# A change to a kernel

A Trainium2 kernel in Tile. Each change is traced through the code before it is run; then its result is given, and at the end why.

## The reference

~~~python
import numpy as np
import jax
import jax.numpy as jnp
def _softmax(x, axis=-1):
    return jax.nn.softmax(x, axis=axis)
def _gelu(x):
    return jax.nn.gelu(x, approximate=True)
def _silu(x):
    return jax.nn.silu(x)
def _sigmoid(x):
    return jax.nn.sigmoid(x)
def _layernorm(x, axis=-1, eps=1e-05):
    m = jnp.mean(x, axis=axis, keepdims=True)
    v = jnp.var(x, axis=axis, keepdims=True)
    return (x - m) / jnp.sqrt(v + eps)
def _scatter_add(tgt, idx, src, axis=0):
    return tgt.at[idx].add(src)
def _segment_sum(src, seg, n):
    return jax.ops.segment_sum(src, seg, n)
kernel_name = 'mk_xattn_seq_d1_seqx_r2_da25b8'
def setup_inputs(seed: int=0):
    np.random.seed(seed)
    _w = jnp.asarray
    def _rec_inputs():
        import jax
        import jax.numpy as jnp
        _rk = jax.random.key(seed)
        x = -0.0002928 + 1 * jax.random.normal(jax.random.fold_in(_rk, 1), (4, 2048, 512), jnp.float32)
        _lenS = 2048 - jax.random.randint(jax.random.fold_in(_rk, 7), (4,), 0, max(1, 2048 // 4) + 1, jnp.int32)
        _lenS2 = 77 - jax.random.randint(jax.random.fold_in(_rk, 8), (4,), 0, max(1, 77 // 4) + 1, jnp.int32)
        _ctx_1024P = jax.random.normal(jax.random.fold_in(_rk, 11), (4, 16, 512), jnp.float32)
        _ctx_1024c = jax.random.dirichlet(jax.random.fold_in(_rk, 511), 0.3 * jnp.ones((16,), jnp.float32), (4, 77))
        _ctx_1024t = jnp.einsum('bsk,bkd->bsd', _ctx_1024c, _ctx_1024P)
        _ctx_1024t = _ctx_1024t * jax.lax.rsqrt(jnp.mean(jnp.square(_ctx_1024t)) + 1e-12) * 0.953939
        ctx_1024 = -1.39393e-06 + 0.999914 * (_ctx_1024t + 0.3 * jax.random.normal(jax.random.fold_in(_rk, 611), (4, 77, 512), jnp.float32))
        _validS = jnp.arange(2048)[None, :] < _lenS[:, None]
        _validS2 = jnp.arange(77)[None, :] < _lenS2[:, None]
        _causal = jnp.tril(jnp.ones((2048, 2048), dtype=bool))
        mask_BxSxS2_bk1 = jnp.broadcast_to(_validS2[:, None, :], (4, 2048, 77))
        return (x, ctx_1024, mask_BxSxS2_bk1)
    x, ctx_1024, mask_BxSxS2_bk1 = _rec_inputs()
    def _L0_xattn_setup():
        import jax, jax.numpy as jnp
        import numpy as np
        B, S, D, H = (2, 1024, 512, 16)
        HD = D // H
        EPS = 1e-05
        key = jax.random.key(seed)
        ks = jax.random.split(key, 9)
        q = jax.random.normal(ks[0], (B, S, D), dtype=jnp.float32)
        k = jax.random.normal(ks[1], (B, S, D), dtype=jnp.float32)
        v = jax.random.normal(ks[2], (B, S, D), dtype=jnp.float32)
        sc = 1.0 / np.sqrt(D)
        wq = jax.random.normal(ks[3], (D, D), dtype=jnp.float32) * sc
        wk = jax.random.normal(ks[4], (D, D), dtype=jnp.float32) * sc
        wv = jax.random.normal(ks[5], (D, D), dtype=jnp.float32) * sc
        wo = jax.random.normal(ks[6], (D, D), dtype=jnp.float32) * sc
        gamma = jnp.ones((D,), dtype=jnp.float32)
        beta = jnp.zeros((D,), dtype=jnp.float32)
        causal = ~jnp.tril(jnp.ones((S, S), dtype=bool))
        mask = jnp.broadcast_to(causal, (B, S, S))
        return {'q': q, 'k': k, 'v': v, 'wq': wq, 'wk': wk, 'wv': wv, 'wo': wo, 'gamma': gamma, 'beta': beta, 'mask': mask}
    _L0_xattn_all = _L0_xattn_setup()
    _L0_xattn_in = {k: v for k, v in _L0_xattn_all.items() if k in ('wq', 'wk', 'wv', 'wo', 'gamma', 'beta')}
    del _L0_xattn_all
    return {'x': x, 'ctx_1024': ctx_1024, 'mask_BxSxS2_bk1': mask_BxSxS2_bk1, 'L0_xattn_wq': _L0_xattn_in['wq'], 'L0_xattn_wk': _L0_xattn_in['wk'], 'L0_xattn_wv': _L0_xattn_in['wv'], 'L0_xattn_wo': _L0_xattn_in['wo'], 'L0_xattn_gamma': _L0_xattn_in['gamma'], 'L0_xattn_beta': _L0_xattn_in['beta']}
def reference(x, ctx_1024, mask_BxSxS2_bk1, L0_xattn_wq, L0_xattn_wk, L0_xattn_wv, L0_xattn_wo, L0_xattn_gamma, L0_xattn_beta):
    import jax
    import jax.numpy as jnp
    def _L0_xattn_ref(q, k, v, wq, wk, wv, wo, gamma, beta, mask):
        import jax, jax.numpy as jnp
        import numpy as np
        B, S, D, H = (2, 1024, 512, 16)
        HD = D // H
        EPS = 1e-05
        Bq, Lq, _ = q.shape
        Lk = k.shape[1]
        qs = (q @ wq).reshape(Bq, Lq, H, HD).transpose(0, 2, 1, 3)
        ks_ = (k @ wk).reshape(Bq, Lk, H, HD).transpose(0, 2, 1, 3)
        vs = (v @ wv).reshape(Bq, Lk, H, HD).transpose(0, 2, 1, 3)
        scores = jnp.einsum('bhqd,bhkd->bhqk', qs, ks_) / jnp.sqrt(jnp.float32(HD))
        scores = jnp.where(mask[:, None, :, :], -jnp.inf, scores)
        attn_w = jax.nn.softmax(scores, axis=-1)
        attn = jnp.einsum('bhqk,bhkd->bhqd', attn_w, vs)
        attn = attn.transpose(0, 2, 1, 3).reshape(Bq, Lq, H * HD)
        out = attn @ wo + q
        mu = jnp.mean(out, axis=-1, keepdims=True)
        var = jnp.mean((out - mu) ** 2, axis=-1, keepdims=True)
        return (out - mu) / jnp.sqrt(var + EPS) * gamma + beta
    x = _L0_xattn_ref(x, ctx_1024, ctx_1024, L0_xattn_wq, L0_xattn_wk, L0_xattn_wv, L0_xattn_wo, L0_xattn_gamma, L0_xattn_beta, mask_BxSxS2_bk1)
    return x
_drawn_inputs = setup_inputs
def setup_inputs(seed=0):
    import zlib
    import numpy as np
    out = dict(_drawn_inputs(seed))
    spreads = {'L0_xattn_gamma': (1.0, 0.2), 'L0_xattn_beta': (0.0, 0.1)}
    factors = {}
    for name, (base, spread) in spreads.items():
        noise = np.random.default_rng([zlib.crc32(name.encode()), seed]).standard_normal(out[name].shape)
        drawn = base * np.exp(spread * noise) if base else spread * noise
        out[name] = jnp.asarray(drawn.astype(out[name].dtype))
    for name, factor in factors.items():
        out[name] = (out[name] * factor).astype(out[name].dtype)
    return out
~~~

## The kernel

This version passes the check below.

~~~python
import contextlib
from contextlib import ExitStack
import concourse.bass as bass
import concourse.tile as tile
from concourse import mybir
from concourse._compat import with_exitstack
F32 = mybir.dt.float32
F32R = mybir.dt.float32r
BF16 = mybir.dt.bfloat16
U8 = mybir.dt.uint8
AF = mybir.ActivationFunctionType
ALU = mybir.AluOpType
AX = mybir.AxisListType
PSUM = bass.MemoryType.PSUM
P = 128
D = 512
H = 16
HD = 32
NK = 77
TAIL_K = 19
NK2 = NK + TAIL_K
NP = H // 2
PW = 160
GH = 4
NG = H // GH
HEADS = [GH * g + j for j in range(GH) for g in range(NG)]
NC_D = D // P
BLK = 256
GRP = 2 * BLK
MASKED = -3.0e38
CEIL = 2.9e38
EPS = 1.0e-5
WARM = 8
NPB = 3
KSCALE = 1.0 / HD**0.5
LATE = 48
CUT = 27
JOIN = 6
HALVES = [slice(0, D // 2), slice(D // 2, D)]
PAIR = """
k-7 q4 S T1.30 D b-3.0 a-3.1 T0.1 b-3.1 T0.3 T1.11 i4 e0.1 T1.10 j4 T1.31 T0.2 O-6 g5 e1.11 O-5 L e0.3 f-7 T0.0 t-1
e0.2 T1.14 Q5 +-6 T1.3 +-5 x-4 e0.0 r0 B T1.1 e1.15 n0 Q6 x-3 s-6 e1.10 e1.1 w-7 e1.14 V-2 e1.3 s-5 q5 k-8 f-8 P-1
t0 w-8 r1 a-2.0 n1
"""
JOINT = """ a24.1 b24.0 b24.1 """
ORDER = """
S54 T54.3 i31 e54.3 T54.0 O49 q58 e54.0 k47 T54.2 T54.1 +49 t53 S55 T55.0 T55.1 Q59 f47 x50 x52 T55.3 e54.2 T55.2
e54.1 j31 r54 n54 O48 q59 s49 P26.9s +48 S56 e55.0 P26.4s e55.2 e55.1 e55.3 T56.1 T56.0 P26.6g P26.0s V25 T56.2 x51
r55 a25.0 a25.1 t54 e56.1 S57 e56.2 T56.3 T57.2 Q62 P26.2g P26.8s n55 e56.3 T57.1 Q60 t55 u49 b25.0 e56.0 P26.3g Q63
e57.1 p49 e57.2 T57.3 T57.0 r56 w47 s48 b25.1 P26.5s x59 e57.3 x53 S58 P26.10s P26.7g P27.7g q62 e57.0 k46 n56 q60
P27.0s q63 u48 p48 T58.1 T58.2 P26.1s P27.1s P26.11s T58.3 e58.1 r57 t56 P27.11s n57 Q61 P27.6s f46 e58.2 T58.0 V26
q61 a26.1 t57 a26.0 x55 f48 e58.0 S59 P27.2s T59.2 P27.5s e58.3 T59.3 e59.3 P27.3s P28.4g P27.8s T59.0 O51 b26.0
P28.11g T59.1 P27.9s +51 P28.6g r58 e59.2 P28.5g O50 P27.10s b26.1 s51 e59.1 P27.4s n58 S60 Y0 u51 +50 P28.0s x57
e59.0 P28.7g P28.10s V27 T60.0 T60.1 a27.0 T60.2 a27.1 T60.3 e60.1 r59 t58 w46 P28.3s P28.9s S61 n59 O52 P28.1s
e60.3 b27.0 s50 T61.0 T61.3 t59 f49 u50 e61.0 e61.3 T61.2 b27.1 T61.1 O53 P28.8s P29.1g P29.9g e61.2 O54 S62 +52
e61.1 +53 s52 x54 r61 P28.2s V28 +54 P29.7g e60.2 x62 T62.1 T62.2 O55 p50 n61 e60.0 T62.3 x56 P29.4s r60 n60 T62.0
t61 v51 M0 P29.8s a28.0 a28.1 b28.1 b28.0 f50 t60 +55 O57 e62.2 P29.6s e62.1 P29.5s P29.10s +57 P30.6g P29.3s
P29.11s k51 P29.2s P29.0s P30.10s P30.1s e62.0 e62.3 u52 v52 S63 V29 P30.2s T63.0 P30.9s P30.5g s53 P30.7g P30.11a
s55 T63.1 r62 a29.1 P30.4s T63.3 P30.0s e63.0 P30.3s n62 b29.1 T63.2 O56 a29.0 b29.0 e63.1 I54 u53 e63.3 P30.8s s57
h63.0 y55 t62 +56 f51 O59 u55 e63.2 x58 O58 x60 k52 m63.0 y54 V30 h63.1 m63.1 I56 U62.7s U62.6s +59 J56 a30.1 u56
U62.4s U62.8s R63.0 U62.9s x61 U62.11s s59 y57 a30.0 u57 +58 u59 b30.1 b30.0 U62.5s z57 R63.1 y53 J54 R63.3 U62.1s
U62.0a R63.2 w48 E63.0a f52 w51 s58 U62.10s O60 U62.3s +60 w50 O61 U62.2a w52 y58 X63 M1 z53 E63.1a v56 v59 s60 z55
+61 y60 E63.2a u54 W62 u58 k56 E63.3a w49 w57 u60 z54 k59 c62 w54 I61 J61 W63 f56 z58 c63 d62 y61 w53 z60 w55 u61
f59 O62 w56 d63 z61 +62 s62 y62 w58 w61 w59 O63 u62 s63 z62 w60 y63 u63 w62 z63 w63
"""
@with_exitstack
def xattn_layernorm(
    ctx: ExitStack,
    tc: tile.TileContext,
    x: bass.AP,
    xT: bass.AP,
    xT0: bass.AP,
    ctxT: bass.AP,
    mask: bass.AP,
    wq: bass.AP,
    wk: bass.AP,
    wv: bass.AP,
    wo: bass.AP,
    gamma: bass.AP,
    beta: bass.AP,
    out: bass.AP,
):
    nc = tc.nc
    NB = mask.shape[0]
    TPB = mask.shape[2]
    NT = NB * TPB
    NBLK = NT // 2
    ctx.enter_context(tc.manual_schedule())
    const = ctx.enter_context(tc.tile_pool(name="const", bufs=1))
    sb = ctx.enter_context(tc.tile_pool(name="sb", bufs=2))
    ps = ctx.enter_context(tc.tile_pool(name="ps", bufs=8, space=PSUM))
    ring, kept, rows, summed = [], set(), {}, set()
    held = {}
    def bank(name):
        while len(ring) % 8 in kept:
            ring.append(ring[-8])
        ring.append(ring[-8] if kept else ps.tile([P, 512], F32, tag="mm", name=name))
        return ring[-1]
    def keep(k):
        rows[k] = bank(f"row_{k}")
        kept.add((len(ring) - 1) % 8)
        nc.scalar.copy(rows[k], (gam, bet)[k])
    const.tile([P, 96], F32, name="pad")
    wqh = const.tile([P, NC_D, D], F32R, name="wqh")
    wql = const.tile([P, NC_D, D], F32R, name="wql")
    woh = const.tile([P, NC_D, D], F32R, name="woh")
    wol = const.tile([P, NC_D, D], F32R, name="wol")
    kct = const.tile([P, NG, NB, NK2], F32, name="kct")
    vsb = const.tile([NK2, NB, D], F32, name="vsb")
    gam = const.tile([P, D], F32, name="gam")
    bet = const.tile([P, D], F32, name="bet")
    small = const.tile([P, 128], F32, name="small")
    ident = const.tile([P, D // 2], F32, name="ident")
    warm = ident.bitcast(BF16)
    ident = ident[:, :P]
    unit = ident.bitcast(F32R)
    mhalf, mneg, gates, meps = small[:, 0:2], small[:, 2:4], small[:, 4:5], small[:, 5:7]
    mcol = small[:, None, 7:8]
    last_st = small[:, 8:20].rearrange("p (n s) -> p n s", n=2)
    pbuf = [const.tile([P, NP, PW], F32, name=f"pbuf{i}") for i in range(NPB)]
    vm = small[:NK2, 64:128].rearrange("p (a r) -> p a r", a=2)
    stage_a = sb.tile([P, 2, NC_D, D], F32, tag="PT", name="stage_a")
    stage_b = sb.tile([P, 2, NC_D, D], F32, tag="PT", name="stage_b")
    ctx_f = sb.tile([P, NC_D, NB, NK2], F32, tag="B0", bufs=1, name="ctx_f")
    ctx_h = sb.tile([P, NC_D, NB, P], F32R, tag="B1", bufs=1, name="ctx_h")
    wvh = [sb.tile([P, D], F32R, tag="o", bufs=8, name=f"wvh{c}") for c in range(NC_D)]
    wv2 = [sb.tile([P, 2, D], F32R, tag=t, name=f"wvl{t}") for t in ("AH", "AL")]
    wvl = [wv2[c // 2][:, c % 2] for c in range(NC_D)]
    ctx_2 = [sb.tile([P, 2, NB, P], F32R, tag=t, name=f"ctx_l{t}") for t in ("AH", "AL")]
    ctx_s = [[ctx_h[:, c], ctx_2[c // 2][:, c % 2]] for c in range(NC_D)]
    def wview(w, c):
        return w[c * P : (c + 1) * P, :]
    def split(hi, lo, src):
        nc.scalar.copy(hi, src)
        nc.vector.tensor_tensor(lo, src, hi.bitcast(F32), ALU.subtract)
    def slot(h):
        g, j = divmod(h, GH)
        return 2 * (NG * (j // 2) + g) + j % 2
    def keys_of(h):
        return slice(TAIL_K, NK2) if h % 2 == 0 else slice(0, NK)
    fx, gx, qd, qp, bat, pts = {}, {}, {}, {}, {}, {}
    scs, nmax, sums, bts, at, pas = {}, {}, {}, {}, {}, {}
    od, pos, mvs, rns, vd, ris, ends, flips = {}, {}, {}, {}, {}, {}, {}, {}
    def load_xT(g, c):
        fx[g, c] = sb.tile([P, 2, GRP], F32, tag="xtf", name=f"xtf_{g}_{c}")
        nc.sync.dma_start(fx[g, c], xT[g, :, c : c + 2])
    def cast_xT(g, c):
        if g not in gx:
            gx[g] = [sb.tile([P, NC_D, GRP], F32R, tag=t, name=f"{t}_{g}") for t in ("xth", "xtl")]
        nc.scalar.copy(gx[g][0][:, c : c + 2], fx[g, c])
    def split_xT(g, c):
        h, l = (a[:, c : c + 2] for a in gx[g])
        nc.gpsimd.tensor_tensor(l, fx.pop((g, c)), h.bitcast(F32), ALU.subtract)
    def q_rows(pq, m, g, rs):
        h, l = gx[g]
        n = 0
        for c in range(NC_D):
            for w, r in ((wqh, h), (wqh, l), (wql, h)):
                wc = w[:, c, m * P : (m + 1) * P]
                if n == 6 and m % 2 and g > JOIN // 4 + 1:
                    for cols in HALVES:
                        nc.tensor.matmul(pq[:, cols], wc, r[:, c, cols], start=False, stop=False)
                else:
                    nc.tensor.matmul(pq, wc, r[:, c, rs], start=(n == 0), stop=(n == 11))
                n += 1
    def q_visit(g, m):
        if g not in qd:
            qd[g] = sb.tile([P, NG, GRP], F32, tag="q", name=f"q_{g}")
        pq = qp[g, m] = bank(f"pq_{g}_{m}")
        if g:
            q_rows(pq, m, g, slice(0, GRP))
        else:
            for i in range(2):
                q_rows(pq[:, i * BLK : (i + 1) * BLK], m + i, 0, slice(BLK, GRP))
    def q_evac(g, m):
        pq = qp.pop((g, m))
        if g:
            nc.vector.tensor_copy(qd[g][:, m, :], pq)
        else:
            nc.vector.tensor_copy(qd[0][:, m : m + 2, BLK:], pq.rearrange("p (m r) -> p m r", m=2))
    def keys_part(pks, m, cs):
        for c in cs:
            n = 0
            for w, i in ((woh, 0), (woh, 1), (wol, 0)):
                nc.tensor.matmul(
                    pks[m][:, : NB * (NK + 1)],
                    w[:, c, m * P : (m + 1) * P],
                    ctx_s[c][i][:, :, : NK + 1],
                    start=(c == 0 and n == 0),
                    stop=(c == NC_D - 1 and n == 2),
                )
                n += 1
    def keys_evac(pks, m):
        for i, eng in ((m, nc.scalar), (m + 1, nc.vector)):
            pk = pks[i][:, : NB * (NK + 1)].rearrange("p (b k) -> p b k", b=NB)[:, :, :NK]
            for dst, src in ((kct[:, i, :, TAIL_K:], pk), (kct[:, i, :, :TAIL_K], pk[:, :, NK - TAIL_K :])):
                if eng is nc.scalar:
                    eng.activation(dst, src, AF.Copy, scale=KSCALE)
                else:
                    eng.tensor_scalar(dst, src, KSCALE, None, ALU.mult)
    def value_rows():
        vi = sb.tile([NK2, 2, 32], F32, tag="o", bufs=8, name="vi")
        for q0 in range(0, NK2, 32):
            for a, (z0, z1) in enumerate(((NK, NK2), (NK - TAIL_K, NK))):
                nc.vector.memset(vi[q0 : q0 + 32, a], 1.0)
                lo, hi = max(z0, q0), min(z1, q0 + 32)
                if lo < hi:
                    nc.vector.memset(vi[q0 : q0 + 32, a, lo - q0 : hi - q0], 0.0)
        nc.vector.transpose(vm, vi)
    def deal_last():
        for a in (ctx_h, *ctx_2):
            dealt = a[:, :, NB - 1, :NK2].rearrange("p c (r k) -> p c r k", k=32)
            nc.scalar.copy(a[:, :, : NB - 1, NK2:], dealt.bitcast(F32))
    def values(r):
        pv = bank(f"pv_{r}")
        n = 0
        for c in range(NC_D):
            for i, v in ((0, wvh), (0, wvl), (1, wvh)):
                nc.tensor.matmul(pv, ctx_s[c][i][:, r, :], v[c], start=(n == 0), stop=(n == 11))
                n += 1
        vd[r] = pv
    def values_evac(r):
        pv = vd.pop(r)
        for b, p0, k0, n in ((r, 0, 0, NK2), (NB - 1, NK2, 32 * r, 32)):
            src, dst = (a.rearrange("p (q a d) -> p q a d", a=2, d=HD) for a in (pv[p0 : p0 + n], vsb[k0 : k0 + n, b]))
            rows_of = vm[k0 : k0 + n, :, 0][:, None, :, None].to_broadcast((n, NP, 2, HD))
            nc.vector.tensor_tensor(dst, src, rows_of, ALU.mult)
    def load_wv():
        for c in range(NC_D):
            nc.sync.dma_start(stage_b[:, 0, c], wview(wv, c))
            nc.gpsimd.dma_start(wvh[c], wview(wv, c))
    def gate(src):
        nc.gpsimd.tensor_copy(gates, src)
    def split_wv():
        for c in range(NC_D):
            nc.vector.tensor_tensor(wvl[c], stage_b[:, 0, c], wvh[c].bitcast(F32), ALU.subtract)
    def load_wo():
        for c in range(NC_D):
            nc.sync.dma_start(stage_b[:, 1, c], wview(wo, c))
        nc.gpsimd.dma_start(woh, wo.rearrange("(c p) e -> p c e", p=P))
        nc.sync.dma_start(gam, gamma.to_broadcast((P, D)))
        nc.sync.dma_start(bet, beta.to_broadcast((P, D)))
    def split_wo(c):
        nc.gpsimd.tensor_tensor(wol[:, c], stage_b[:, 1, c], woh[:, c].bitcast(F32), ALU.subtract)
    def load_mask(b):
        m8 = sb.tile([P, TPB, NK2], U8, tag="m8", bufs=1, name=f"m8_{b}")
        nc.sync.dma_start(m8, mask[b])
        mb = sb.tile([P, TPB, NK2], BF16, tag="mb", name=f"mb_{b}")
        bat[b] = (mb, m8)
    def mask_bias(b, ts=slice(0, TPB)):
        mb, m8 = bat[b]
        nc.vector.tensor_scalar(mb[:, ts], m8[:, ts], MASKED, None, ALU.mult)
    def mask_quarter(b, i):
        mb, m8 = bat[b]
        ts = slice(i * TPB // 4, (i + 1) * TPB // 4)
        nc.vector.tensor_tensor(mb[:, ts], m8[:, ts], mcol.to_broadcast((P, TPB // 4, NK2)), ALU.mult)
    def scores(t):
        nmax[t] = sb.tile([P, H], F32, tag="nm", bufs=3, name=f"nm_{t}")
        sums[t] = sb.tile([P, H], F32, tag="sum", bufs=3, name=f"sum_{t}")
        sc = [bank(f"sc_{t}_{j}") for j in range(GH)]
        scs[t] = {(g, j): sc[j][:, g * NK : (g + 1) * NK] for g in range(NG) for j in range(GH)}
        for g in range(NG):
            for half in range(0, P, P // 2):
                for j in range(GH):
                    score(t, g, j, half, P // 2)
    def score(t, g, j, r0, n):
        q = slice(HD * j, HD * (j + 1))
        at = (t % 4) * P + r0
        nc.tensor.matmul(
            scs[t][g, j][r0 : r0 + n],
            qd[t // 4][q, g, at : at + n],
            kct[q, g, t // TPB, keys_of(j)],
            start=True,
            stop=True,
        )
    def scores_pair(b):
        for t in (2 * b, 2 * b + 1):
            nmax[t] = sb.tile([P, H], F32, tag="nm", bufs=3, name=f"nm_{t}")
            sums[t] = sb.tile([P, H], F32, tag="sum", bufs=3, name=f"sum_{t}")
            scs[t] = {}
        own = [bank(f"sc_{b}_{j}") for j in range(GH)]
        both = [bank(f"sc_{b}_{j}") for j in ("e", "f")]
        units = []
        for j in range(GH):
            mine = [(2 * b, g) for g in range(NG)] + [(2 * b + 1, g) for g in range(NG)]
            for i, (t, g) in enumerate(mine):
                bk, at = (own[j], i) if i < 6 else (both[j // 2], 2 * (j % 2) + i - 6)
                scs[t][g, j] = bk[:, at * NK : (at + 1) * NK]
            units.append(mine[6:] + mine[:6] if j % 2 == 0 else mine)
        for i in range(6):
            for half in range(0, P, P // 2):
                for j in range(GH):
                    score(*units[j][i], j, half, P // 2)
        held[b] = units
    def scores_rest(b):
        units = held.pop(b)
        for i in (6, 7):
            for js in ((0, 2), (3, 1)):
                for half in range(0, P, P // 2):
                    for j in js:
                        score(*units[j][i], j, half, P // 2)
    def maxima(t, lo, hi):
        pb = pbuf[t % NPB]
        mb = bat[t // TPB][0]
        nm = nmax[t]
        for h in HEADS[lo:hi]:
            g, j = divmod(h, GH)
            i = slot(h)
            nc.vector.tensor_tensor_reduce(
                pb[:, i // 2, (i % 2) * NK : (i % 2 + 1) * NK],
                scs[t][g, j],
                mb[:, t % TPB, keys_of(h)],
                -1.0,
                CEIL,
                ALU.add,
                ALU.min,
                accum_out=nm[:, i : i + 1],
            )
    def exps(t, lo, hi):
        pb = pbuf[t % NPB]
        for i in map(slot, HEADS[lo:hi]):
            p = pb[:, i // 2, (i % 2) * NK : (i % 2 + 1) * NK]
            nc.scalar.activation(
                p, p, AF.Exp, bias=nmax[t][:, i : i + 1], scale=-1.0, accum_out=sums[t][:, i : i + 1]
            )
    def recip(t):
        ris[t] = sb.tile([P, H], F32, tag="ri", bufs=3, name=f"ri_{t}")
        nc.vector.reciprocal(ris[t], sums[t])
    def normalise(t):
        pv = pbuf[t % NPB][:, :, : 2 * NK].rearrange("p q (a k) -> p q a k", a=2)
        rv = ris[t].rearrange("p (q a) -> p q a", a=2)[:, :, :, None]
        nc.gpsimd.tensor_tensor(pv, pv, rv.to_broadcast((P, NP, 2, NK)), ALU.mult)
    def half_view(ap, r):
        return ap[:, r * H // 2 : (r + 1) * H // 2]
    def recip_half(t, r):
        if t not in ris:
            ris[t] = sb.tile([P, H], F32, tag="ri", bufs=3, name=f"ri_{t}")
        nc.vector.reciprocal(half_view(ris[t], r), half_view(sums[t], r))
    def normalise_half(t, r):
        pv = pbuf[t % NPB][:, r * NG : (r + 1) * NG, : 2 * NK].rearrange("p q (a k) -> p q a k", a=2)
        rv = half_view(ris[t], r).rearrange("p (q a) -> p q a", a=2)[:, :, :, None]
        nc.gpsimd.tensor_tensor(pv, pv, rv.to_broadcast((P, NG, 2, NK)), ALU.mult)
    def transp(t):
        b, tt = divmod(t, 2)
        if b not in bts:
            bts[b] = sb.tile([P, 5, 2 * NP * 32], F32, tag=f"B{b % 2}", bufs=1, name=f"B_{b}")
        if b < NBLK - 1:
            bt = bts[b].rearrange("p c (q t r) -> p c q t r", q=NP, t=2)[:, :, :, tt, :]
        else:
            bt = bts[b].rearrange("p c (t q r) -> p c q t r", q=NP, t=2)[:, :, :, tt, :]
        nc.vector.transpose(
            bt.rearrange("p c q r -> p q c r"),
            pbuf[t % NPB].rearrange("p q (c r) -> p q c r", c=5),
        )
    def regroup_part(b, n, queue, cols=slice(0, 2 * NP * 32)):
        if b not in pts:
            pts[b] = sb.tile([P, 4, 2, 2 * NP * 32], F32, tag="PT", name=f"PT_{b}")
        c, i = divmod(n, 4)
        bt = bts[b][32 * i : 32 * i + 32, :, cols]
        src = bt[:, 2:3].to_broadcast((32, 2, cols.stop - cols.start)) if c == 2 else bt[:, c : c + 4 : 3]
        queue.dma_start(pts[b][32 * c : 32 * c + 32, i, :, cols], src)
    def regroup(b):
        for n in range(12):
            regroup_part(b, n, nc.sync)
    def regroup_tile(t, n, queue):
        tt = t % 2
        regroup_part(t // 2, n, queue, slice(tt * NP * 32, (tt + 1) * NP * 32))
    def flip(t, i):
        pr = flips[t, i] = bank(f"pr_{t}_{i}")
        for k in range(GH):
            q, a = divmod(GH * i + k, 2)
            nc.tensor.transpose(pr[:NK, k * P : (k + 1) * P], pbuf[t % NPB][:, q, a * NK : (a + 1) * NK], ident)
    def flipped(t):
        b, tt = divmod(t, 2)
        if b not in pts:
            pts[b] = sb.tile([P, 4, 2, 2 * NP * 32], F32, tag="PT", name=f"PT_{b}")
        return pts[b].rearrange("p i a (t x r) -> p (i a) t x r", t=2, r=P)[:NK, :, tt]
    def flip_evac(t, i, copy):
        rows_of = flips[t, i][:NK].rearrange("p (q a r) -> p q a r", q=2, a=2)
        copy(flipped(t)[:, 2 * i : 2 * i + 2], rows_of)
    def av(b):
        pt = pts[b].rearrange("p i a (q t r) -> p i a q t r", q=NP, t=2)
        for i in range(2):
            pas[b, i] = bank(f"pa_{b}_{i}")
        for g in range(NG):
            for j in range(GH):
                h = g * GH + j
                nc.tensor.matmul(
                    pas[b, g // 2][HD * j : HD * (j + 1), (g % 2) * BLK : (g % 2 + 1) * BLK],
                    vsb[:, 2 * b // TPB, HD * h : HD * (h + 1)],
                    pt[:NK2, :, h % 2, slot(h) // 2].rearrange("p i t r -> p t i r"),
                    start=True,
                    stop=True,
                )
    def av_flipped(t):
        b, tt = divmod(t, 2)
        pas[b, tt] = bank(f"pa_{b}_{tt}")
        turned = spare(NG - 1)[:NK]
        for g in range(NG):
            for j in range(GH):
                h = g * GH + j
                nc.tensor.matmul(
                    pas[b, tt][HD * j : HD * (j + 1), g * P : (g + 1) * P],
                    (turned if h % 2 else vsb[:NK, NB - 1])[:, HD * h : HD * (h + 1)],
                    flipped(t)[:, slot(h) // 2, slot(h) % 2],
                    start=True,
                    stop=True,
                )
    def av_tile(t):
        if (t, 0) in flips:
            av_flipped(t)
            return
        b, tt = divmod(t, 2)
        pt = pts[b].rearrange("p i a (t q r) -> p i a t q r", q=NP, t=2)
        pas[b, tt] = bank(f"pa_{b}_{tt}")
        for g in range(NG):
            for j in range(GH):
                h = g * GH + j
                nc.tensor.matmul(
                    pas[b, tt][HD * j : HD * (j + 1), g * P : (g + 1) * P],
                    vsb[:, t // TPB, HD * h : HD * (h + 1)],
                    pt[:NK2, :, h % 2, tt, slot(h) // 2],
                    start=True,
                    stop=True,
                )
    def at_part(b, k, i, by_tile):
        if by_tile:
            return at[b][k][:, :, i * P : (i + 1) * P], pas[b, i].rearrange("p (m r) -> p m r", m=NG)
        return at[b][k][:, 2 * i : 2 * i + 2], pas[b, i].rearrange("p (m r) -> p m r", m=2)
    def av_hi(b, i, by_tile=False):
        if b not in at:
            at[b] = [sb.tile([P, NG, BLK], F32R, tag=t, name=f"{t}_{b}") for t in ("AH", "AL")]
        nc.scalar.copy(*at_part(b, 0, i, by_tile))
    def av_lo(b, i, by_tile=False):
        hv, pv = at_part(b, 0, i, by_tile)
        nc.vector.tensor_tensor(at_part(b, 1, i, by_tile)[0], pv, hv.bitcast(F32), ALU.subtract)
    def place(t):
        if t < NT - 8:
            od[t] = sb.tile([P, D], F32, tag="o", bufs=8, name=f"o_{t}")
        elif t < NT - 4:
            if 0 not in ends:
                ends[0] = sb.tile([P, NC_D, GRP], F32R, tag="xth", name="o_end").bitcast(F32)
            od[t] = ends[0][:, t % 4]
        else:
            if t // 2 not in ends:
                ends[t // 2] = sb.tile([P, 2, GRP], F32, tag="xtf", name=f"o_end_{t}")
            od[t] = ends[t // 2][:, t % 2]
    def load_x(t):
        place(t)
        nc.sync.dma_start(od[t], x[t * P : (t + 1) * P, :])
    def resid(t):
        pos[t] = bank(f"po_{t}")
        if t < NT - 4:
            nc.tensor.matmul(pos[t], ident, od[t], start=True, stop=False)
            return
        place(t)
        for c in range(NC_D):
            for n, part in enumerate(gx[t // 4]):
                rows_t = part[:, c, t % 4 * P : (t % 4 + 1) * P]
                nc.tensor.matmul(pos[t][:, c * P : (c + 1) * P], rows_t, unit, start=(c == 0 and n == 0), stop=False)
    def o_proj(t):
        b, tt = divmod(t, 2)
        rs = slice(tt * P, tt * P + P)
        ah, al = at[b]
        first = t not in pos
        if first:
            pos[t] = bank(f"po_{t}")
        prods = [(n == 2, c, a, w) for c in range(NC_D) for n, (a, w) in enumerate(((ah, woh), (ah, wol), (al, woh)))]
        if t >= 2 * CUT:
            prods.sort(key=lambda p: p[0])
        halves = [slice(0, D)] if t < NT - 1 else HALVES
        for cols in halves:
            for n, (_, c, a, w) in enumerate(prods):
                go = first and n == 0 and cols.start == 0
                done = n == 11 and cols.stop == D
                nc.tensor.matmul(pos[t][:, cols], a[:, c, rs], w[:, c, cols], start=go, stop=done)
    def residual(t):
        nc.vector.tensor_tensor(od[t], pos.pop(t), od[t], ALU.add)
    def moments(t):
        b, tt = divmod(t, 2)
        st = sb.tile([P, 6], F32, tag="st", bufs=3, name=f"st_{t}")
        nc.vector.bn_stats(st, od[t])
        if tt == 0:
            mvs[b] = sb.tile([P, 2, 2], F32, tag="mv", bufs=3, name=f"mv_{b}")
            rns[b] = sb.tile([P, 2, 2], F32, tag="rn", bufs=3, name=f"rn_{b}")
        mv, rn = mvs[b], rns[b]
        nc.vector.bn_aggr(mv[:, tt, :], st)
        if tt == 1:
            nc.gpsimd.tensor_tensor(rn[:, 0, :], mv[:, :, 1], meps, ALU.add)
            nc.gpsimd.tensor_tensor(rn[:, 0, :], rn[:, 0, :], mhalf, ALU.pow)
            nc.gpsimd.tensor_tensor(rn[:, 1, :], mv[:, :, 0], rn[:, 0, :], ALU.mult)
            nc.gpsimd.tensor_tensor(rn[:, 1, :], rn[:, 1, :], mneg, ALU.mult)
    def scale(t):
        o = od[t]
        tt = t % 2
        rn = rns[t // 2]
        nc.scalar.activation(o, o, AF.Identity, bias=rn[:, 1, tt : tt + 1], scale=rn[:, 0, tt : tt + 1])
    def affine(t):
        o = od[t]
        nc.gpsimd.tensor_tensor(o, o, gam, ALU.mult)
        nc.gpsimd.tensor_tensor(o, o, bet, ALU.add)
    def store(t):
        nc.sync.dma_start(out[t * P : (t + 1) * P, :], od.pop(t))
    def moments_one(t):
        if t < NT - 1:
            st = sb.tile([P, 6], F32, tag="st", bufs=3, name=f"st_{t}")
            nc.vector.bn_stats(st, pos.get(t, od[t]))
        else:
            st = last_st
            for n, cols in enumerate(HALVES):
                nc.vector.bn_stats(st[:, n], pos.get(t, od[t])[:, cols])
        mvs[t, 1] = sb.tile([P, 4], F32, tag="mvt", bufs=64 - LATE, name=f"mvt_{t}")
        nc.vector.bn_aggr(mvs[t, 1][:, :2], st)
    def spare(i):
        if "spare" not in ends:
            ends["spare"] = sb.tile([P, NG, GRP], F32, tag="q", name="spare")
        return ends["spare"][:, i]
    def turn_values():
        v = spare(NG - 1)
        nc.sync.dma_start(v[:TAIL_K], vsb[NK:, NB - 1])
        nc.sync.dma_start(v[TAIL_K:NK], vsb[: NK - TAIL_K, NB - 1])
    def act_mean(t):
        mvs[t, 1] = sb.tile([P, 4], F32, tag="mvt", bufs=64 - LATE, name=f"mvt_{t}")
        nc.scalar.activation(
            spare(t % (NG - 1)), pos.get(t, od[t]), AF.Identity, scale=1.0 / D, accum_out=mvs[t, 1][:, 0:1]
        )
    def act_squares(t):
        mv = mvs[t, 1]
        nc.scalar.activation(
            spare(t % (NG - 1)), pos.get(t, od[t]), AF.Square, bias=mv[:, 0:1], scale=-1.0, accum_out=mv[:, 1:2]
        )
        summed.add(t)
    def rsqrt_one(t):
        mv = mvs[t, 1]
        if t in summed:
            nc.gpsimd.tensor_scalar(mv[:, 2:3], mv[:, 1:2], 1.0 / D, meps[:, :1], ALU.mult, ALU.add)
        else:
            nc.gpsimd.tensor_tensor(mv[:, 2:3], mv[:, 1:2], meps[:, :1], ALU.add)
        nc.gpsimd.tensor_tensor(mv[:, 2:3], mv[:, 2:3], mhalf[:, :1], ALU.pow)
    def bias_one(t):
        mv = mvs[t, 1]
        nc.gpsimd.tensor_tensor(mv[:, 3:4], mv[:, 0:1], mv[:, 2:3], ALU.mult)
        nc.gpsimd.tensor_tensor(mv[:, 3:4], mv[:, 3:4], mneg[:, :1], ALU.mult)
    def scale_one(t):
        mv = mvs[t, 1]
        nc.scalar.activation(od[t], pos.pop(t, od[t]), AF.Identity, bias=mv[:, 3:4], scale=mv[:, 2:3])
    def pool_scale(t):
        mv = mvs[t, 1]
        nc.gpsimd.tensor_scalar(od[t], od[t], mv[:, 0:1], mv[:, 2:3], ALU.subtract, ALU.mult)
    def stretch(t):
        nc.scalar.activation(od[t], od[t], AF.Identity, scale=mvs[t, 1][:, 2:3])
    def shift(t):
        nc.gpsimd.tensor_tensor(od[t], od[t], bet, ALU.add)
    def centre(t):
        row = gam if t in pos else rows.get(0, gam)
        nc.vector.scalar_tensor_tensor(od[t], pos.pop(t, od[t]), mvs[t, 1][:, 0:1], row, ALU.subtract, ALU.mult)
    def finish_last(t):
        for cols, queue in zip(HALVES, (nc.sync, nc.scalar)):
            o = od[t][:, cols]
            nc.vector.scalar_tensor_tensor(o, o, mvs[t, 1][:, 2:3], rows.get(1, bet)[:, cols], ALU.mult, ALU.add)
            queue.dma_start(out[t * P : (t + 1) * P, cols], o)
    def finish(t):
        nc.vector.scalar_tensor_tensor(od[t], od[t], mvs[t, 1][:, 2:3], rows.get(1, bet), ALU.mult, ALU.add)
    nc.gpsimd.memset(ident[:, : P // 2], 0.0)
    nc.gpsimd.memset(mhalf, -0.5)
    nc.gpsimd.memset(mneg, -1.0)
    nc.gpsimd.memset(meps, EPS)
    nc.gpsimd.memset(mcol, MASKED)
    for pb in pbuf:
        nc.gpsimd.memset(pb[:, :, 2 * NK :], 0.0)
    pw = bank("pw")
    for i in range(WARM):
        nc.tensor.matmul(pw, warm[:, :P], warm[:, None, :P].to_broadcast((P, 4, P)), start=True, stop=True)
    for i in range(18):
        nc.tensor.matmul(pw[:, :32], warm[:, :P], warm[:, :32], start=True, stop=True)
    for c in range(0, NC_D, 2):
        fx[0, c] = sb.tile([P, 2, GRP], F32, tag="xtf", name=f"xtf_0_{c}")
    gx[0] = [sb.tile([P, NC_D, GRP], F32R, tag=t, name=f"{t}_0") for t in ("xth", "xtl")]
    qd[0] = sb.tile([P, NG, GRP], F32, tag="q", name="q_0")
    x0h, x0l = (a[:, :, :BLK] for a in gx[0])
    f0 = {c: fx[0, c].rearrange("p c r -> p (c r)").rearrange("p (h c r) -> p h c r", h=2, c=2) for c in (0, 2)}
    for c in range(0, NC_D, 2):
        nc.sync.dma_start(f0[c][:, 0], xT0[0, :, c : c + 2])
        (nc.sync if c else nc.scalar).dma_start(stage_a[:, 0, c], wview(wq, c))
        nc.sync.dma_start(stage_a[:, 0, c + 1], wview(wq, c + 1))
    for c in range(NC_D):
        if c % 2 == 0:
            nc.sync.dma_start(ctx_f[:, c : c + 2], ctxT[:, c : c + 2])
        nc.sync.dma_start(stage_a[:, 1, c], wview(wk, c))
    load_mask(0)
    for c in range(0, NC_D, 2):
        nc.sync.dma_start(f0[c][:, 1], xT0[1, :, c : c + 2])
    value_rows()
    pq0 = [bank(f"pq_0_{m}") for m in range(NG)]
    for c in range(NC_D):
        if c == 0:
            nc.vector.tensor_copy(wqh[:, 0], stage_a[:, 0, 0])
        split(x0h[:, c], x0l[:, c], f0[c // 2 * 2][:, 0, c % 2])
        if c == 0:
            nc.vector.tensor_tensor(wql[:, 0], stage_a[:, 0, 0], wqh[:, 0].bitcast(F32), ALU.subtract)
        else:
            split(wqh[:, c], wql[:, c], stage_a[:, 0, c])
        for n, (w, r) in enumerate(((wqh, x0h), (wqh, x0l), (wql, x0h))):
            for m in range(NG):
                nc.tensor.matmul(
                    pq0[m][:, :BLK],
                    w[:, c, m * P : (m + 1) * P],
                    r[:, c, :],
                    start=(c == 0 and n == 0),
                    stop=(c == NC_D - 1 and n == 2),
                )
    for c in range(NC_D):
        split(ctx_s[c][0][:, :, :NK2], ctx_s[c][1][:, :, :NK2], ctx_f[:, c])
        split(woh[:, c], wol[:, c], stage_a[:, 1, c])
    for m in range(0, NG, 2):
        nc.scalar.copy(qd[0][:, m, :BLK], pq0[m][:, :BLK])
        nc.vector.tensor_copy(qd[0][:, m + 1, :BLK], pq0[m + 1][:, :BLK])
    pks = [bank(f"pk_{m}") for m in range(NG)]
    for c in range(NC_D):
        for m in range(NG):
            keys_part(pks, m, (c,))
    for c in range(0, NC_D, 2):
        split(*(a[:, c : c + 2, BLK:] for a in gx[0]), f0[c][:, 1])
    deal_last()
    q_visit(0, 0)
    mask_bias(0, slice(0, TPB // 2))
    gate(stage_a[:, 1, NC_D - 1, D - 1 :])
    load_wv()
    for m in range(0, NG, 2):
        keys_evac(pks, m)
    for c in range(0, NC_D, 2):
        fx[1, c] = stage_a[:, 0, c : c + 2]
        nc.sync.dma_start(fx[1, c], xT[1, :, c : c + 2])
    for c in range(0, NC_D, 2):
        load_xT(2, c)
    NGRP = NT // 4
    early = {0: [(0, 2)], 1: [(1, 0), (1, 1)], 2: [(1, 2), (1, 3)], 3: [], 4: [(2, 0), (2, 1)]}
    casts = {0: [(1, 0), (1, 2)], 2: [(2, 0), (2, 2)]}
    def visits(u):
        return early[u] if u in early else [divmod(u + 5, 4)] * (u + 5 < 4 * NGRP)
    def pieces(u):
        return casts.get(u) or [((u + 8) // 4, u % 4)] * (u + 8 < 4 * NGRP)
    evac = [(0, 0)]
    for u in range(0, JOIN, 2):
        n = u // 2
        m, k = divmod(u, TPB)
        for q in pieces(u + 2):
            if u >= 4:
                load_xT(*q)
        for t in (u - 4, u - 3):
            if t >= 0:
                load_x(t)
        scores(u)
        maxima(u, 0, H // 2)
        if u == 2:
            recip(1)
            normalise(1)
            split_wo(0)
            split_wo(1)
        for q in evac:
            q_evac(*q)
        maxima(u, H // 2, H)
        for q in pieces(u):
            cast_xT(*q)
        exps(u, 0, H)
        for q in pieces(u):
            split_xT(*q)
        if u == 0:
            mask_bias(0, slice(TPB // 2, TPB))
        if u >= 6:
            o_proj(u - 6)
        for v in {2: (0,)}.get(u, ()):
            values(v)
        for q in visits(u):
            q_visit(*q)
        if u >= 6:
            residual(u - 6)
            moments(u - 6)
        if u == 2:
            load_xT(*pieces(4)[0])
        if u == 2:
            transp(0)
        if u:
            transp(u - 1)
            regroup(n - 1)
        if u == 2:
            values_evac(0)
        if u == 4:
            values_evac(2)
        if u >= 8:
            scale(u - 8)
            scale(u - 7)
        if u >= 8:
            affine(u - 8)
        if u != 2:
            for q in visits(u):
                q_evac(*q)
        if u == 0:
            load_wo()
            nc.gpsimd.memset(ident, 0.0)
            nc.gpsimd.affine_select(unit, unit, [[-1, P]], ALU.not_equal, 1.0, base=0, channel_multiplier=1)
        if k == TPB - 6 and m + 1 < NB:
            load_mask(m + 1)
        if k == TPB - 4 and m + 1 < NB:
            mask_bias(m + 1)
        if u:
            recip(u)
        if u >= 4:
            av(n - 2)
            av_hi(n - 2, 0)
            av_hi(n - 2, 1)
        scores(u + 1)
        maxima(u + 1, 0, H // 4)
        if u >= 4:
            av_lo(n - 2, 0)
        maxima(u + 1, H // 4, H // 2)
        if u >= 4:
            av_lo(n - 2, 1)
        maxima(u + 1, H // 2, H)
        if u == 0:
            split_wv()
            recip(0)
        if u == 2:
            for q in visits(u):
                q_evac(*q)
        normalise(u)
        for c in {2: (2, 3)}.get(u, ()):
            split_wo(c)
        if u >= 8:
            affine(u - 7)
        exps(u + 1, 0, H // 4)
        exps(u + 1, H // 4, H)
        if u >= 5:
            o_proj(u - 5)
        if u >= 5:
            residual(u - 5)
        if u >= 4:
            transp(u)
        if u == 2:
            values(1)
            values_evac(1)
            values(2)
        evac = visits(u + 1)
        for q in evac:
            q_visit(*q)
        if u >= 5:
            moments(u - 5)
        if u:
            recip(u + 1)
            normalise(u + 1)
        if u == 2:
            transp(2)
        if u >= 8:
            store(u - 8)
            store(u - 7)
    tile_ops = {
        "S": scores, "r": recip, "n": normalise, "t": transp, "W": av_tile, "x": load_x, "X": resid, "O": o_proj,
        "+": residual, "u": rsqrt_one, "y": centre, "z": finish, "k": scale, "f": affine, "w": store,
        "v": bias_one, "K": stretch, "G": shift, "p": pool_scale, "I": act_mean, "J": act_squares, "M": keep,
    }
    tile_parts = {"T": maxima, "e": exps}
    visits = {"Q": q_visit, "q": q_evac}
    inputs = {"g": load_xT, "i": cast_xT, "j": split_xT}
    q4, by = H // 4, {"s": nc.sync, "a": nc.scalar, "g": nc.gpsimd}
    def do(op, k, part=0, queue="s"):
        if op == "k" and k >= LATE:
            scale_one(k)
        elif op == "z" and k == NT - 1:
            finish_last(k)
        elif op == "w" and k == NT - 1:
            od.pop(k)
        elif op in tile_ops:
            tile_ops[op](k)
        elif op in tile_parts:
            lo, size = (q4 * part, q4) if part < 10 else (2 * part - 20, 2) if part < 20 else (part - 20, 1)
            tile_parts[op](k, lo, lo + size)
        elif op == "s":
            (moments_one if k >= LATE else moments)(k)
        elif op in "hm":
            (recip_half if op == "h" else normalise_half)(k, part)
        elif op in visits:
            visits[op](*divmod(k, 4))
        elif op in inputs:
            inputs[op](k // 2, k % 2 * 2)
        elif op == "P":
            regroup_part(k, part, by[queue])
        elif op == "U":
            regroup_tile(k, part, by[queue])
        elif op == "R":
            flip(k, part)
        elif op == "E":
            flip_evac(k, part, nc.vector.tensor_copy if queue == "v" else nc.scalar.copy)
        elif op == "Y":
            turn_values()
        elif op == "V":
            av(k)
        elif op in "ab":
            (av_hi if op == "a" else av_lo)(k, part)
        else:
            (av_hi if op == "c" else av_lo)(k // 2, k % 2, True)
    def read(word):
        op, (k, part) = word[0], (word[1:] + ".").split(".")[:2]
        queue = part[-1:] if part[-1:].isalpha() else ""
        return op, int(k or 0), int(part[: len(part) - len(queue)] or 0), queue or "s"
    def pair(n):
        u = 2 * n
        words = PAIR.split()
        if n == JOIN // 2:
            words.remove("O-6")
            words.insert(words.index("D"), "O-6")
        for word in words:
            op, k, part, queue = read(word)
            if op == "S":
                scores_pair(n)
            elif op == "D":
                scores_rest(n)
            elif op in "LB":
                m, at = divmod(u, TPB)
                if m + 1 < NB and op == "L" and at == TPB - 10:
                    load_mask(m + 1)
                elif m + 1 < NB and op == "B" and at >= TPB - 8:
                    mask_quarter(m + 1, (at - TPB + 8) // 2)
            elif op == "P" and "." not in word:
                regroup(n + k)
            elif op in "Qq":
                if op == "Q" or divmod(2 * n + k, 4) in qp:
                    do(op, 2 * n + k)
            elif op in "gij":
                do(op, n + k)
            elif op in "PVab":
                if op in "PV" or n + k > JOIN // 2 - 3:
                    do(op, n + k, part, queue)
            elif u + k >= 0:
                do(op, u + k, part, queue)
    for n in range(JOIN // 2, CUT):
        pair(n)
    for word in (JOINT + ORDER).split():
        do(*read(word))
def kernel(
    x,
    ctx_1024,
    mask_BxSxS2_bk1,
    L0_xattn_wq,
    L0_xattn_wk,
    L0_xattn_wv,
    L0_xattn_wo,
    L0_xattn_gamma,
    L0_xattn_beta,
):
    import numpy as np
    import concourse.bacc as bacc
    from concourse.bass_utils import run_bass_kernel_spmd
    x = np.asarray(x)
    c = np.asarray(ctx_1024)
    mk = np.asarray(mask_BxSxS2_bk1)
    B, S, Dm = x.shape
    N = B * S
    xf = np.ascontiguousarray(x.reshape(N, Dm))
    arrays = {
        "x": xf,
        "xT": np.ascontiguousarray(xf.reshape(N // GRP, GRP, Dm // P, P).transpose(0, 3, 2, 1)),
        "xT0": np.ascontiguousarray(xf[:GRP].reshape(2, BLK, Dm // P, P).transpose(0, 3, 2, 1)),
        "ctxT": np.ascontiguousarray(
            np.concatenate([c, c[:, NK - TAIL_K :]], 1).reshape(B, NK2, Dm // P, P).transpose(3, 2, 0, 1)
        ),
        "mask": np.ascontiguousarray(
            np.concatenate([mk[..., NK - TAIL_K :], mk], -1).reshape(B, S // P, P, NK2).transpose(0, 2, 1, 3)
        ),
        "wq": np.ascontiguousarray(L0_xattn_wq),
        "wk": np.ascontiguousarray(L0_xattn_wk),
        "wv": np.ascontiguousarray(L0_xattn_wv),
        "wo": np.ascontiguousarray(L0_xattn_wo),
        "gamma": np.ascontiguousarray(L0_xattn_gamma).reshape(1, Dm),
        "beta": np.ascontiguousarray(L0_xattn_beta).reshape(1, Dm),
    }
    nc = bacc.Bacc("TRN2", target_bir_lowering=False, num_devices=1, dynamic_dma_scratch_size=8192)
    args = [
        nc.dram_tensor(n, a.shape, mybir.dt.from_np(a.dtype), kind="ExternalInput").ap() for n, a in arrays.items()
    ]
    o = nc.dram_tensor("out", (N, Dm), F32, kind="ExternalOutput").ap()
    with tile.TileContext(nc, schedule_with_timeline_sim=True) as tc:
        xattn_layernorm(tc, *args, o)
    r = run_bass_kernel_spmd(nc, [arrays], core_ids=[0])
    return r.results[0]["out"].reshape(B, S, Dm)
~~~

## The check

Each version is built for the chip and then run in the instruction-level simulator with its race detector on. The run must end, and the outputs must be finite and agree with the reference within bounds. A version can fail by a data race, a semaphore race, a deadlock, NaN or inf, wrong values, a read of memory that it has not written, or a refusal by the build. The simulator fills memory that was never written with NaN and refuses most reads of bytes that still belong to an earlier tile. Tile gives a tile its slot at its first write; tiles of one tag take their slots in the order in which the code first writes them, while other ready work may be reordered; a deadlock over slots is found when the kernel is built.

## Change 1, to the kernel above

~~~diff
--- before.py
+++ after.py
@@ -44,24 +44,25 @@
 """
 JOINT = """ a24.1 b24.0 b24.1 """
 ORDER = """
-S54 T54.3 i31 e54.3 T54.0 O49 q58 e54.0 k47 T54.2 T54.1 +49 t53 S55 T55.0 T55.1 Q59 f47 x50 x52 T55.3 e54.2 T55.2
-e54.1 j31 r54 n54 O48 q59 s49 P26.9s +48 S56 e55.0 P26.4s e55.2 e55.1 e55.3 T56.1 T56.0 P26.6g P26.0s V25 T56.2 x51
-r55 a25.0 a25.1 t54 e56.1 S57 e56.2 T56.3 T57.2 Q62 P26.2g P26.8s n55 e56.3 T57.1 Q60 t55 u49 b25.0 e56.0 P26.3g Q63
-e57.1 p49 e57.2 T57.3 T57.0 r56 w47 s48 b25.1 P26.5s x59 e57.3 x53 S58 P26.10s P26.7g P27.7g q62 e57.0 k46 n56 q60
-P27.0s q63 u48 p48 T58.1 T58.2 P26.1s P27.1s P26.11s T58.3 e58.1 r57 t56 P27.11s n57 Q61 P27.6s f46 e58.2 T58.0 V26
-q61 a26.1 t57 a26.0 x55 f48 e58.0 S59 P27.2s T59.2 P27.5s e58.3 T59.3 e59.3 P27.3s P28.4g P27.8s T59.0 O51 b26.0
-P28.11g T59.1 P27.9s +51 P28.6g r58 e59.2 P28.5g O50 P27.10s b26.1 s51 e59.1 P27.4s n58 S60 Y0 u51 +50 P28.0s x57
-e59.0 P28.7g P28.10s V27 T60.0 T60.1 a27.0 T60.2 a27.1 T60.3 e60.1 r59 t58 w46 P28.3s P28.9s S61 n59 O52 P28.1s
-e60.3 b27.0 s50 T61.0 T61.3 t59 f49 u50 e61.0 e61.3 T61.2 b27.1 T61.1 O53 P28.8s P29.1g P29.9g e61.2 O54 S62 +52
-e61.1 +53 s52 x54 r61 P28.2s V28 +54 P29.7g e60.2 x62 T62.1 T62.2 O55 p50 n61 e60.0 T62.3 x56 P29.4s r60 n60 T62.0
-t61 v51 M0 P29.8s a28.0 a28.1 b28.1 b28.0 f50 t60 +55 O57 e62.2 P29.6s e62.1 P29.5s P29.10s +57 P30.6g P29.3s
-P29.11s k51 P29.2s P29.0s P30.10s P30.1s e62.0 e62.3 u52 v52 S63 V29 P30.2s T63.0 P30.9s P30.5g s53 P30.7g P30.11a
-s55 T63.1 r62 a29.1 P30.4s T63.3 P30.0s e63.0 P30.3s n62 b29.1 T63.2 O56 a29.0 b29.0 e63.1 I54 u53 e63.3 P30.8s s57
-h63.0 y55 t62 +56 f51 O59 u55 e63.2 x58 O58 x60 k52 m63.0 y54 V30 h63.1 m63.1 I56 U62.7s U62.6s +59 J56 a30.1 u56
-U62.4s U62.8s R63.0 U62.9s x61 U62.11s s59 y57 a30.0 u57 +58 u59 b30.1 b30.0 U62.5s z57 R63.1 y53 J54 R63.3 U62.1s
-U62.0a R63.2 w48 E63.0a f52 w51 s58 U62.10s O60 U62.3s +60 w50 O61 U62.2a w52 y58 X63 M1 z53 E63.1a v56 v59 s60 z55
-+61 y60 E63.2a u54 W62 u58 k56 E63.3a w49 w57 u60 z54 k59 c62 w54 I61 J61 W63 f56 z58 c63 d62 y61 w53 z60 w55 u61
-f59 O62 w56 d63 z61 +62 s62 y62 w58 w61 w59 O63 u62 s63 z62 w60 y63 u63 w62 z63 w63
+i31 O49 q58 k47 +49 t53 A27 T55.30 D27 T54.3 e54.3 T54.0 e54.0 T54.2 T54.1 T55.11 T55.10 T55.1 Q59 f47 x50 x52 T55.3
+e54.2 T55.31 T55.14 e54.1 j31 r54 n54 O48 q59 s49 P26.9s +48 e55.0 P26.4s e55.2 e55.1 e55.3 P26.6g P26.0s V25 x51 r55
+a25.0 a25.1 t54 A28 T57.30 D28 T56.1 T56.0 T56.2 e56.1 e56.2 T56.3 T57.31 T57.14 Q62 P26.2g P26.8s n55 e56.3 T57.1 Q60
+t55 u49 b25.0 e56.0 P26.3g Q63 e57.1 p49 e57.2 T57.3 T57.11 T57.10 r56 w47 s48 b25.1 P26.5s x59 e57.3 x53 P26.10s
+P26.7g P27.7g q62 e57.0 k46 n56 q60 P27.0s q63 u48 p48 P26.1s P27.1s P26.11s r57 t56 P27.11s n57 Q61 P27.6s f46 V26
+q61 a26.1 t57 a26.0 x55 f48 A29 T59.30 D29 T58.1 T58.2 T58.3 e58.1 e58.2 T58.0 e58.0 P27.2s T59.31 T59.14 P27.5s e58.3
+T59.3 e59.3 P27.3s P28.4g P27.8s T59.11 T59.10 O51 b26.0 P28.11g T59.1 P27.9s +51 P28.6g r58 e59.2 P28.5g O50 P27.10s
+b26.1 s51 e59.1 P27.4s n58 Y0 u51 +50 P28.0s x57 e59.0 P28.7g P28.10s V27 a27.0 a27.1 r59 t58 w46 P28.3s P28.9s A30
+T61.30 D30 T60.0 T60.1 T60.2 T60.3 e60.1 n59 O52 P28.1s e60.3 b27.0 s50 T61.11 T61.10 T61.3 t59 f49 u50 e61.0 e61.3
+T61.31 T61.14 b27.1 T61.1 O53 P28.8s P29.1g P29.9g e61.2 O54 S62 +52 e61.1 +53 s52 x54 r61 P28.2s V28 +54 P29.7g e60.2
+x62 T62.1 T62.2 O55 p50 n61 e60.0 T62.3 x56 P29.4s r60 n60 T62.0 t61 v51 M0 P29.8s a28.0 a28.1 b28.1 b28.0 f50 t60 +55
+O57 e62.2 P29.6s e62.1 P29.5s P29.10s +57 P30.6g P29.3s P29.11s k51 P29.2s P29.0s P30.10s P30.1s e62.0 e62.3 u52 v52
+S63 V29 P30.2s T63.0 P30.9s P30.5g s53 P30.7g P30.11a s55 T63.1 r62 a29.1 P30.4s T63.3 P30.0s e63.0 P30.3s n62 b29.1
+T63.2 O56 a29.0 b29.0 e63.1 I54 u53 e63.3 P30.8s s57 h63.0 y55 t62 +56 f51 O59 u55 e63.2 x58 O58 x60 k52 m63.0 y54 V30
+h63.1 m63.1 I56 U62.7s U62.6s +59 J56 a30.1 u56 U62.4s U62.8s R63.0 U62.9s x61 U62.11s s59 y57 a30.0 u57 +58 u59 b30.1
+b30.0 U62.5s z57 R63.1 y53 J54 R63.3 U62.1s U62.0a R63.2 w48 E63.0a f52 w51 s58 U62.10s O60 U62.3s +60 w50 O61 U62.2a
+w52 y58 X63 M1 z53 E63.1a v56 v59 s60 z55 +61 y60 E63.2a u54 W62 u58 k56 E63.3a w49 w57 u60 z54 k59 c62 w54 I61 J61
+W63 f56 z58 c63 d62 y61 w53 z60 w55 u61 f59 O62 w56 d63 z61 +62 s62 y62 w58 w61 w59 O63 u62 s63 z62 w60 y63 u63 w62
+z63 w63
 """
 @with_exitstack
 def xattn_layernorm(
@@ -757,6 +758,7 @@
         "S": scores, "r": recip, "n": normalise, "t": transp, "W": av_tile, "x": load_x, "X": resid, "O": o_proj,
         "+": residual, "u": rsqrt_one, "y": centre, "z": finish, "k": scale, "f": affine, "w": store,
         "v": bias_one, "K": stretch, "G": shift, "p": pool_scale, "I": act_mean, "J": act_squares, "M": keep,
+        "A": scores_pair, "D": scores_rest,
     }
     tile_parts = {"T": maxima, "e": exps}
     visits = {"Q": q_visit, "q": q_evac}
~~~

### Trace

1. The diff, hunk by hunk.
 - `ORDER`: S54 to S61 are removed; `A27 T55.30 D27`, `A28 T57.30 D28`, `A29 T59.30 D29`, `A30 T61.30 D30` are added. The maxima of 55, 57, 59 and 61 are re-cut into parts 30, 31, 14, 10, 11, with 1 and 3 kept; some words move. Touched: PSUM tag "mm" (8 banks), `pbuf`, tags nm and sum, and `qd`. From S62 on the words match.
 - `tile_ops`: "A" maps to `scores_pair` and "D" to `scores_rest`.

2. Dispatch. `read("A27")` gives ("A", 27, 0, "s"). `op in tile_ops` comes before every substring test such as `op in "hm"`, so `scores_pair(27)` and `scores_rest(27)` are called. `held[b] = units` in A meets `held.pop(b)` in D. The tiles are 54/55, 56/57, 58/59 and 60/61, each scored once; 62 and 63 keep `scores`. Closed.

3. Do the re-cut maxima cover 16 heads, after the scores they read? A part from 10 to 19 covers `2 * part - 20`, size 2; a part of 20 or more covers `part - 20`, size 1. For 55: .30 is index 10, .31 is 11, .14 is 8-9, .10 is 0-1, .11 is 2-3, .1 is 4-7, .3 is 12-15: sixteen. 57, 59 and 61 carry the same seven parts.
 T55.30 stands between A and D. HEADS[10] is j=2, g=2. For even j, `mine[6:] + mine[:6]` puts (55, 2) first, so A writes it in bank f, position 0. Closed by `units.append(mine[6:] + mine[:6] if j % 2 == 0 else mine)`.

4. Does each exp follow its maxima? 54: T54.3/e54.3, T54.0/e54.0, T54.2 and T54.1 before e54.2 and e54.1. 55: T55.11 and .10 before e55.0; .31 and .14 before e55.2. 57: .31, .14, .1 before e57.1 and e57.2; .3, .11, .10 before e57.3 and e57.0. 58: all four before their e. 59: T59.3 before e59.3, T59.14 before e59.2, T59.1 before e59.1. 60: T60.0 to .3 come first. 61: .11, .10, .3 before e61.0 and e61.3; .31 and .14 before e61.2; .1 before e61.1. Each r follows four e words: r58 after e58.3, r59 after e59.0, r60 after e60.0. Then n, then t. Closed.

5. `pbuf[t % 3]`: has the former tile been transposed before the new maxima write? T55.30 takes buffer 1 of tile 52 (`t0` in the last pair). T54 takes 51's. T57.30 takes 54's: `t54` precedes A28. T56 takes 53's: `t53`. T59.30 takes 56's: `t56` precedes A29. T58 takes 55's: `t55` precedes. T61.30 takes 58's: `t58` precedes A30. T60 takes 57's: `t57` precedes. No value is overwritten early.

6. Are the queries ready and alive? A27 reads group 13, complete earlier. A28 reads group 14; q58 and q59 both precede it, with q56 and q57 in the last pair. A30 reads group 15; q62, q60, q63 and q61 all precede A29. Tag q has two slots. Group 15 first writes at q62, after D27, the last reader of group 13. `spare` first writes at Y0, after D29, the last reader of group 14. Closed.

7. Tags nm and sum, three slots each. First writes of nm run 53, 52, 55, 54, 57, 56, 59, 58, 61, 60, 62. 60 needs 59 or 58 finished: e59.3, .2, .1, .0 precede A30. 58 needs 57 or 56 finished: 57's four e words precede A29. 63 needs 61: finished before S63. Sum: 57 needs r54, 58 needs r55, 59 needs r56, 60 needs r57, 61 needs r58; all precede. Closed.

8. Block buffers. `t56` overwrites B0 of block 26; P26 parts 9,4,6,0,2,8,3,5,10,7,1,11 all precede it. `t58` overwrites B1 of block 27; its twelfth part, P27.4s, precedes it.

9. PSUM banks: can first writes always get one of 8 slots? At ORDER's start Q58 is open; q58 and +49 close it and O49. A27 takes six. All reads of 54/55 precede V25. At A28 the live banks are V25's two plus six: eight.
 Q62 comes before b25.0, so V25 is still open. Which bank is free? own[2] holds j=2 of 56 and of 57 at g 0-1; T56.2 and T57.14 have closed it. Q60 follows T57.1, which closes own[1]. Q63 follows b25.0. Closed.
 A29: V26's two plus six. O51 follows T59.14, .3 and .10: several are closed.

10. A30: V27's two plus six is eight. O52 stands before b27.0 and before any T61 except .30. T60 alone closes no bank, because every own[j] still holds tile 61 at g 0-1. At O52's place all eight banks are open. Does this deadlock?
 O52 waits on TensorE. The next release is b27.0 on VectorE, the last reader of `pas[27, 0]` after a27.0. Ahead of b27.0 on VectorE stand T60.* (scores already issued by A30 and D30). b27.0 writes AL of block 27, whose slot was block 25's, read by O50 and O51, both issued before. Nothing there needs O52 or a later matmul. a27.0 precedes on ScalarE, and e60.* needs only T60. The wait is one-way, so TensorE stalls and resumes; other ready work may go on while a first write lacks a slot.
 O53 and O54 then follow T61.10 and later reads; S62 follows T61.1, with every score bank closed.

11. Does `keep` still see the same ring? Before, 8 x 4 = 32 banks; now 4 x 6 = 24. The difference is 8, so positions modulo 8 hold. The last eight at M0 are still S62's four, V28's two, O55 and row_0. Closed by `ring.append(ring[-8] if kept else ...)`.

12. Bank collisions. Banks e and f each receive two row tiles: j=0 then j=1, and j=2 then j=3. The Trainium skill's PSUM page says different row tiles must not access one bank at once. A writes e from j=0 only, in i=0 and 1; D writes e from j=1 last, in `((0, 2), (3, 1))`. For f, D's j=3 follows A's j=2 with T55.30 between them: T55.30's read of f waits for A's j=2 writes, and D's j=3 write waits for that read. T55.30's read of f against D's write of f is ordered by Tile's per-bank tracking, on a declared tile. No overlap shows: A's j=0 writes of e come before the j=2 writes that T55.30 waited for, and D's j=1 comes after the j=3 write that waits for T55.30.

13. Other words: Q62 follows i31 and j31; x59 follows Q59, the last reader of group 14's halves; P28.4g follows V26, which frees the PT slot. All close.

14. Weighing: no fault is certain. The riskiest access is O52's first write with eight banks open; it is closed by b27.0, which depends on nothing after O52. The remaining doubt is how strictly the build treats that wait. The forecast is a pass.

Verdict before the run: it passes the check (chance of passing: 85 in 100).

### Result

The version passed the check.

## Why change 1 passed

A near version produced NaN or inf:

~~~text
NonfiniteError: pa_27_1_8343 has 3712 nonfinite elements, 5.6640625%
~~~

From that version to this one:

~~~diff
--- before.py
+++ after.py
@@ -45,13 +45,13 @@
 JOINT = """ a24.1 b24.0 b24.1 """
 ORDER = """
-A27 T55.30 D27 T54.3 i31 e54.3 T54.0 O49 q58 e54.0 k47 T54.2 T54.1 +49 t53 T55.11 T55.10 T55.1 Q59 f47 x50 x52 T55.3
-e54.2 T55.31 T55.14 e54.1 j31 r54 n54 O48 q59 s49 P26.9s +48 A28 T57.30 D28 e55.0 P26.4s e55.2 e55.1 e55.3 T56.1 T56.0
-P26.6g P26.0s V25 T56.2 x51 r55 a25.0 a25.1 t54 e56.1 e56.2 T56.3 T57.31 T57.14 Q62 P26.2g P26.8s n55 e56.3 T57.1 Q60
-t55 u49 b25.0 e56.0 P26.3g Q63 e57.1 p49 e57.2 T57.3 T57.11 T57.10 r56 w47 s48 b25.1 P26.5s x59 e57.3 x53 A29 T59.30
-D29 P26.10s P26.7g P27.7g q62 e57.0 k46 n56 q60 P27.0s q63 u48 p48 T58.1 T58.2 P26.1s P27.1s P26.11s T58.3 e58.1 r57
-t56 P27.11s n57 Q61 P27.6s f46 e58.2 T58.0 V26 q61 a26.1 t57 a26.0 x55 f48 e58.0 P27.2s T59.31 T59.14 P27.5s e58.3
+i31 O49 q58 k47 +49 t53 A27 T55.30 D27 T54.3 e54.3 T54.0 e54.0 T54.2 T54.1 T55.11 T55.10 T55.1 Q59 f47 x50 x52 T55.3
+e54.2 T55.31 T55.14 e54.1 j31 r54 n54 O48 q59 s49 P26.9s +48 e55.0 P26.4s e55.2 e55.1 e55.3 P26.6g P26.0s V25 x51 r55
+a25.0 a25.1 t54 A28 T57.30 D28 T56.1 T56.0 T56.2 e56.1 e56.2 T56.3 T57.31 T57.14 Q62 P26.2g P26.8s n55 e56.3 T57.1 Q60
+t55 u49 b25.0 e56.0 P26.3g Q63 e57.1 p49 e57.2 T57.3 T57.11 T57.10 r56 w47 s48 b25.1 P26.5s x59 e57.3 x53 P26.10s
+P26.7g P27.7g q62 e57.0 k46 n56 q60 P27.0s q63 u48 p48 P26.1s P27.1s P26.11s r57 t56 P27.11s n57 Q61 P27.6s f46 V26
+q61 a26.1 t57 a26.0 x55 f48 A29 T59.30 D29 T58.1 T58.2 T58.3 e58.1 e58.2 T58.0 e58.0 P27.2s T59.31 T59.14 P27.5s e58.3
 T59.3 e59.3 P27.3s P28.4g P27.8s T59.11 T59.10 O51 b26.0 P28.11g T59.1 P27.9s +51 P28.6g r58 e59.2 P28.5g O50 P27.10s
-b26.1 s51 e59.1 P27.4s n58 A30 T61.30 D30 Y0 u51 +50 P28.0s x57 e59.0 P28.7g P28.10s V27 T60.0 T60.1 a27.0 T60.2 a27.1
-T60.3 e60.1 r59 t58 w46 P28.3s P28.9s n59 O52 P28.1s e60.3 b27.0 s50 T61.11 T61.10 T61.3 t59 f49 u50 e61.0 e61.3
+b26.1 s51 e59.1 P27.4s n58 Y0 u51 +50 P28.0s x57 e59.0 P28.7g P28.10s V27 a27.0 a27.1 r59 t58 w46 P28.3s P28.9s A30
+T61.30 D30 T60.0 T60.1 T60.2 T60.3 e60.1 n59 O52 P28.1s e60.3 b27.0 s50 T61.11 T61.10 T61.3 t59 f49 u50 e61.0 e61.3
 T61.31 T61.14 b27.1 T61.1 O53 P28.8s P29.1g P29.9g e61.2 O54 S62 +52 e61.1 +53 s52 x54 r61 P28.2s V28 +54 P29.7g e60.2
 x62 T62.1 T62.2 O55 p50 n61 e60.0 T62.3 x56 P29.4s r60 n60 T62.0 t61 v51 M0 P29.8s a28.0 a28.1 b28.1 b28.0 f50 t60 +55
~~~

The closest danger is the reuse of `pbuf[t % NPB]` with `NPB = 3`. `T57.30` writes the buffer of tile 54, `T59.30` that of 56 and `T61.30` that of 58, so `t54`, `t56` and `t58` must come first. Here the words read `t54 A28 T57.30`, `t56` before `A29 T59.30`, and `t58` before `A30 T61.30`.

The near version had `A28 T57.30 D28` ahead of `t54`. The maxima wrote negated, masked scores of tile 57, before any exp, over normalised weights of tile 54, and `t54` then transposed them. Tile's ordering keeps accesses in written order, so this is a wrong order rather than a race.

The message fits. `HEADS[10]` is head 10 (g=2, j=2), and `pas[b, g // 2]` puts it in `pa_27_1`, on 32 partitions and 128 columns for tile 54, at most 4096 elements. The 3712 reported are 29 × 128. Masked entries near 3.0e38 times `vsb`, summed, likely overflow in 29 of the 32 output rows.

The near order makes the same error for `T59.30` before `t56` and `T61.30` before `t58`; the message shows neither, since their blocks 28 and 29 reach `av` only after the reported block 27. The deciding rule comes from the code: a buffer's transpose must precede the maxima three tiles later.

On a chip. No chip run of this version is shown, and a pass in the simulator leaves that open.

The trace in hindsight. The forecast was right. Step 5 decided it: "T57.30 takes 54's: `t54` precedes A28", with the same check for 56 and 58; these are exactly the places where the near version broke. Recounted: seven parts give 16 heads, the twelve P26 and twelve P27 parts precede `t56` and `t58`, and 32 banks became 24, a difference of 8. Step 14 named O52's first write as the riskiest access, while the near failure lay in `pbuf`, which step 5 had already closed. The pass settles the doubt on O52: the build accepts that wait. Step 12's closing on bank tracking rests partly on builder behaviour.

To carry over. When maxima move earlier in an order string with buffers chosen by `t % NPB`, check for each first write, even a single-head part such as `T57.30`, that the transpose of tile t - NPB already stands before it.
